# Order of the transition MLP's second layer and the involution's first projection on the tensor engine, with fewer warm-up matmuls

A Trainium2 kernel in raw Bass, reviewed for correctness before it was run.

## The reference

~~~python
import numpy as np
import jax
import jax.numpy as jnp
def _softmax(x, axis=-1):
    return jax.nn.softmax(x, axis=axis)
def _gelu(x):
    return jax.nn.gelu(x, approximate=True)
def _silu(x):
    return jax.nn.silu(x)
def _sigmoid(x):
    return jax.nn.sigmoid(x)
def _layernorm(x, axis=-1, eps=1e-05):
    m = jnp.mean(x, axis=axis, keepdims=True)
    v = jnp.var(x, axis=axis, keepdims=True)
    return (x - m) / jnp.sqrt(v + eps)
def _scatter_add(tgt, idx, src, axis=0):
    return tgt.at[idx].add(src)
def _segment_sum(src, seg, n):
    return jax.ops.segment_sum(src, seg, n)
kernel_name = 'mk_conv_seq_d2_conv_nhwc128_r4_c4fa64'
def setup_inputs(seed: int=0):
    np.random.seed(seed)
    _w = jnp.asarray
    def _rec_inputs():
        import jax
        import jax.numpy as jnp
        _gk = jax.random.key(seed)
        x = 7.22e-05 + 1 * jax.random.normal(jax.random.fold_in(_gk, 1), (1, 64, 64, 32), jnp.float32)
        return x
    x = _rec_inputs()
    def _L0_conv_setup():
        import jax, jax.numpy as jnp
        import numpy as np
        B, N, CZ, CH, CA, H, TN = (1, 64, 32, 32, 32, 4, 4)
        def _ln(x, w, b, eps=1e-05):
            m = jnp.mean(x, axis=-1, keepdims=True)
            v = jnp.mean(jnp.square(x - m), axis=-1, keepdims=True)
            return (x - m) * jax.lax.rsqrt(v + eps) * w + b
        def _tri_mul(z, lnw, lnb, apw, apb, agw, agb, bpw, bpb, bgw, bgb, gw, gb, lnow, lnob, zw, zb, outgoing):
            x = _ln(z, lnw, lnb)
            a = jax.nn.sigmoid(x @ agw + agb) * (x @ apw + apb)
            b = jax.nn.sigmoid(x @ bgw + bgb) * (x @ bpw + bpb)
            eq = 'bikc,bjkc->bijc' if outgoing else 'bkic,bkjc->bijc'
            t = jnp.einsum(eq, a, b)
            t = _ln(t, lnow, lnob) @ zw + zb
            return t * jax.nn.sigmoid(x @ gw + gb)
        def _tri_att(z, lnw, lnb, qw, kw, vw, bw, gw, gb, ow, ob):
            Bz, I, J, _ = z.shape
            x = _ln(z, lnw, lnb)
            bias = jnp.einsum('bijc,ch->bhij', x, bw)[:, None]
            q = (x @ qw).reshape(Bz, I, J, H, CA).transpose(0, 1, 3, 2, 4) / np.float32(np.sqrt(CA))
            k = (x @ kw).reshape(Bz, I, J, H, CA).transpose(0, 1, 3, 2, 4)
            v = (x @ vw).reshape(Bz, I, J, H, CA).transpose(0, 1, 3, 2, 4)
            a = jnp.einsum('bihqc,bihkc->bihqk', q, k) + bias
            p = jax.nn.softmax(a, axis=-1)
            o = jnp.einsum('bihqk,bihkc->bihqc', p, v).transpose(0, 1, 3, 2, 4).reshape(Bz, I, J, H * CA)
            o = o * jax.nn.sigmoid(x @ gw + gb)
            return o @ ow + ob
        key = jax.random.key(seed)
        ks = iter(jax.random.split(key, 16))
        def rn(shape, s=0.02):
            return jax.random.normal(next(ks), shape, dtype=jnp.float32) * s
        d = {'z': jax.random.normal(next(ks), (B, N, N, CZ), dtype=jnp.float32)}
        d['tm_ln_in_w'] = jnp.ones((2, CZ))
        d['tm_ln_in_b'] = jnp.zeros((2, CZ))
        for nm, shp in [('ap', (2, CZ, CH)), ('ag', (2, CZ, CH)), ('bp', (2, CZ, CH)), ('bg', (2, CZ, CH)), ('g', (2, CZ, CZ)), ('zo', (2, CH, CZ))]:
            d[f'tm_{nm}_w'] = rn(shp)
            d[f'tm_{nm}_b'] = jnp.zeros((2, shp[-1]))
        d['tm_lnout_w'] = jnp.ones((2, CH))
        d['tm_lnout_b'] = jnp.zeros((2, CH))
        d['ta_ln_w'] = jnp.ones((2, CZ))
        d['ta_ln_b'] = jnp.zeros((2, CZ))
        d['ta_q_w'] = rn((2, CZ, H * CA))
        d['ta_k_w'] = rn((2, CZ, H * CA))
        d['ta_v_w'] = rn((2, CZ, H * CA))
        d['ta_b_w'] = rn((2, CZ, H))
        d['ta_g_w'] = rn((2, CZ, H * CA))
        d['ta_g_b'] = jnp.zeros((2, H * CA))
        d['ta_o_w'] = rn((2, H * CA, CZ))
        d['ta_o_b'] = jnp.zeros((2, CZ))
        d['pt_ln_w'] = jnp.ones((CZ,))
        d['pt_ln_b'] = jnp.zeros((CZ,))
        d['pt_1_w'] = rn((CZ, TN * CZ))
        d['pt_1_b'] = jnp.zeros((TN * CZ,))
        d['pt_2_w'] = rn((TN * CZ, CZ))
        d['pt_2_b'] = jnp.zeros((CZ,))
        return d
    _L0_conv_all = _L0_conv_setup()
    _L0_conv_in = {k: v for k, v in _L0_conv_all.items() if k in ('tm_ln_in_w', 'tm_ln_in_b', 'tm_ap_w', 'tm_ap_b', 'tm_ag_w', 'tm_ag_b', 'tm_bp_w', 'tm_bp_b', 'tm_bg_w', 'tm_bg_b', 'tm_g_w', 'tm_g_b', 'tm_lnout_w', 'tm_lnout_b', 'tm_zo_w', 'tm_zo_b', 'ta_ln_w', 'ta_ln_b', 'ta_q_w', 'ta_k_w', 'ta_v_w', 'ta_b_w', 'ta_g_w', 'ta_g_b', 'ta_o_w', 'ta_o_b', 'pt_ln_w', 'pt_ln_b', 'pt_1_w', 'pt_1_b', 'pt_2_w', 'pt_2_b')}
    del _L0_conv_all
    def _L1_conv_setup():
        import jax, jax.numpy as jnp
        import numpy as np
        K = 5
        G = 8
        BN_EPS = 0.001
        key = jax.random.key(seed)
        ks = jax.random.split(key, 4)
        B, H, W, C = (8, 16, 16, 32)
        r = 4
        Cr = C // r
        x = jax.random.normal(ks[0], (B, H, W, C), jnp.float32)
        w1 = jax.random.normal(ks[1], (C, Cr), jnp.float32) * 0.05
        b1 = jnp.zeros((Cr,), jnp.float32)
        gamma = jnp.ones((Cr,), jnp.float32)
        beta = jnp.zeros((Cr,), jnp.float32)
        mean = jnp.zeros((Cr,), jnp.float32)
        var = jnp.ones((Cr,), jnp.float32)
        w2 = jax.random.normal(ks[2], (Cr, K * K * G), jnp.float32) * 0.05
        b2 = jnp.zeros((K * K * G,), jnp.float32)
        return dict(x=x, w1=w1, b1=b1, gamma=gamma, beta=beta, mean=mean, var=var, w2=w2, b2=b2)
    _L1_conv_all = _L1_conv_setup()
    _L1_conv_in = {k: v for k, v in _L1_conv_all.items() if k in ('w1', 'b1', 'gamma', 'beta', 'mean', 'var', 'w2', 'b2')}
    del _L1_conv_all
    return {'x': x, 'L0_conv_tm_ln_in_w': _L0_conv_in['tm_ln_in_w'], 'L0_conv_tm_ln_in_b': _L0_conv_in['tm_ln_in_b'], 'L0_conv_tm_ap_w': _L0_conv_in['tm_ap_w'], 'L0_conv_tm_ap_b': _L0_conv_in['tm_ap_b'], 'L0_conv_tm_ag_w': _L0_conv_in['tm_ag_w'], 'L0_conv_tm_ag_b': _L0_conv_in['tm_ag_b'], 'L0_conv_tm_bp_w': _L0_conv_in['tm_bp_w'], 'L0_conv_tm_bp_b': _L0_conv_in['tm_bp_b'], 'L0_conv_tm_bg_w': _L0_conv_in['tm_bg_w'], 'L0_conv_tm_bg_b': _L0_conv_in['tm_bg_b'], 'L0_conv_tm_g_w': _L0_conv_in['tm_g_w'], 'L0_conv_tm_g_b': _L0_conv_in['tm_g_b'], 'L0_conv_tm_lnout_w': _L0_conv_in['tm_lnout_w'], 'L0_conv_tm_lnout_b': _L0_conv_in['tm_lnout_b'], 'L0_conv_tm_zo_w': _L0_conv_in['tm_zo_w'], 'L0_conv_tm_zo_b': _L0_conv_in['tm_zo_b'], 'L0_conv_ta_ln_w': _L0_conv_in['ta_ln_w'], 'L0_conv_ta_ln_b': _L0_conv_in['ta_ln_b'], 'L0_conv_ta_q_w': _L0_conv_in['ta_q_w'], 'L0_conv_ta_k_w': _L0_conv_in['ta_k_w'], 'L0_conv_ta_v_w': _L0_conv_in['ta_v_w'], 'L0_conv_ta_b_w': _L0_conv_in['ta_b_w'], 'L0_conv_ta_g_w': _L0_conv_in['ta_g_w'], 'L0_conv_ta_g_b': _L0_conv_in['ta_g_b'], 'L0_conv_ta_o_w': _L0_conv_in['ta_o_w'], 'L0_conv_ta_o_b': _L0_conv_in['ta_o_b'], 'L0_conv_pt_ln_w': _L0_conv_in['pt_ln_w'], 'L0_conv_pt_ln_b': _L0_conv_in['pt_ln_b'], 'L0_conv_pt_1_w': _L0_conv_in['pt_1_w'], 'L0_conv_pt_1_b': _L0_conv_in['pt_1_b'], 'L0_conv_pt_2_w': _L0_conv_in['pt_2_w'], 'L0_conv_pt_2_b': _L0_conv_in['pt_2_b'], 'L1_conv_w1': _L1_conv_in['w1'], 'L1_conv_b1': _L1_conv_in['b1'], 'L1_conv_gamma': _L1_conv_in['gamma'], 'L1_conv_beta': _L1_conv_in['beta'], 'L1_conv_mean': _L1_conv_in['mean'], 'L1_conv_var': _L1_conv_in['var'], 'L1_conv_w2': _L1_conv_in['w2'], 'L1_conv_b2': _L1_conv_in['b2']}
def reference(x, L0_conv_tm_ln_in_w, L0_conv_tm_ln_in_b, L0_conv_tm_ap_w, L0_conv_tm_ap_b, L0_conv_tm_ag_w, L0_conv_tm_ag_b, L0_conv_tm_bp_w, L0_conv_tm_bp_b, L0_conv_tm_bg_w, L0_conv_tm_bg_b, L0_conv_tm_g_w, L0_conv_tm_g_b, L0_conv_tm_lnout_w, L0_conv_tm_lnout_b, L0_conv_tm_zo_w, L0_conv_tm_zo_b, L0_conv_ta_ln_w, L0_conv_ta_ln_b, L0_conv_ta_q_w, L0_conv_ta_k_w, L0_conv_ta_v_w, L0_conv_ta_b_w, L0_conv_ta_g_w, L0_conv_ta_g_b, L0_conv_ta_o_w, L0_conv_ta_o_b, L0_conv_pt_ln_w, L0_conv_pt_ln_b, L0_conv_pt_1_w, L0_conv_pt_1_b, L0_conv_pt_2_w, L0_conv_pt_2_b, L1_conv_w1, L1_conv_b1, L1_conv_gamma, L1_conv_beta, L1_conv_mean, L1_conv_var, L1_conv_w2, L1_conv_b2):
    import jax
    import jax.numpy as jnp
    def _L0_conv_ref(z, tm_ln_in_w, tm_ln_in_b, tm_ap_w, tm_ap_b, tm_ag_w, tm_ag_b, tm_bp_w, tm_bp_b, tm_bg_w, tm_bg_b, tm_g_w, tm_g_b, tm_lnout_w, tm_lnout_b, tm_zo_w, tm_zo_b, ta_ln_w, ta_ln_b, ta_q_w, ta_k_w, ta_v_w, ta_b_w, ta_g_w, ta_g_b, ta_o_w, ta_o_b, pt_ln_w, pt_ln_b, pt_1_w, pt_1_b, pt_2_w, pt_2_b):
        import jax, jax.numpy as jnp
        import numpy as np
        B, N, CZ, CH, CA, H, TN = (1, 64, 32, 32, 32, 4, 4)
        def _ln(x, w, b, eps=1e-05):
            m = jnp.mean(x, axis=-1, keepdims=True)
            v = jnp.mean(jnp.square(x - m), axis=-1, keepdims=True)
            return (x - m) * jax.lax.rsqrt(v + eps) * w + b
        def _tri_mul(z, lnw, lnb, apw, apb, agw, agb, bpw, bpb, bgw, bgb, gw, gb, lnow, lnob, zw, zb, outgoing):
            x = _ln(z, lnw, lnb)
            a = jax.nn.sigmoid(x @ agw + agb) * (x @ apw + apb)
            b = jax.nn.sigmoid(x @ bgw + bgb) * (x @ bpw + bpb)
            eq = 'bikc,bjkc->bijc' if outgoing else 'bkic,bkjc->bijc'
            t = jnp.einsum(eq, a, b)
            t = _ln(t, lnow, lnob) @ zw + zb
            return t * jax.nn.sigmoid(x @ gw + gb)
        def _tri_att(z, lnw, lnb, qw, kw, vw, bw, gw, gb, ow, ob):
            Bz, I, J, _ = z.shape
            x = _ln(z, lnw, lnb)
            bias = jnp.einsum('bijc,ch->bhij', x, bw)[:, None]
            q = (x @ qw).reshape(Bz, I, J, H, CA).transpose(0, 1, 3, 2, 4) / np.float32(np.sqrt(CA))
            k = (x @ kw).reshape(Bz, I, J, H, CA).transpose(0, 1, 3, 2, 4)
            v = (x @ vw).reshape(Bz, I, J, H, CA).transpose(0, 1, 3, 2, 4)
            a = jnp.einsum('bihqc,bihkc->bihqk', q, k) + bias
            p = jax.nn.softmax(a, axis=-1)
            o = jnp.einsum('bihqk,bihkc->bihqc', p, v).transpose(0, 1, 3, 2, 4).reshape(Bz, I, J, H * CA)
            o = o * jax.nn.sigmoid(x @ gw + gb)
            return o @ ow + ob
        def tm(zz, i, outgoing):
            return _tri_mul(zz, tm_ln_in_w[i], tm_ln_in_b[i], tm_ap_w[i], tm_ap_b[i], tm_ag_w[i], tm_ag_b[i], tm_bp_w[i], tm_bp_b[i], tm_bg_w[i], tm_bg_b[i], tm_g_w[i], tm_g_b[i], tm_lnout_w[i], tm_lnout_b[i], tm_zo_w[i], tm_zo_b[i], outgoing)
        def ta(zz, i):
            return _tri_att(zz, ta_ln_w[i], ta_ln_b[i], ta_q_w[i], ta_k_w[i], ta_v_w[i], ta_b_w[i], ta_g_w[i], ta_g_b[i], ta_o_w[i], ta_o_b[i])
        z = z + tm(z, 0, True)
        z = z + tm(z, 1, False)
        z = z + ta(z, 0)
        zt = jnp.swapaxes(z, 1, 2)
        zt = zt + ta(zt, 1)
        z = jnp.swapaxes(zt, 1, 2)
        x = _ln(z, pt_ln_w, pt_ln_b)
        z = z + (jax.nn.relu(x @ pt_1_w + pt_1_b) @ pt_2_w + pt_2_b)
        return z
    def _L1_conv_ref(x, w1, b1, gamma, beta, mean, var, w2, b2):
        import jax, jax.numpy as jnp
        import numpy as np
        K = 5
        G = 8
        BN_EPS = 0.001
        B, H, W, C = x.shape
        pad = (K - 1) // 2
        z = jnp.einsum('bhwc,cd->bhwd', x, w1) + b1
        z = gamma * (z - mean) / jnp.sqrt(var + BN_EPS) + beta
        z = jax.nn.relu(z)
        kern = jnp.einsum('bhwd,dk->bhwk', z, w2) + b2
        kern = kern.reshape(B, H, W, K * K, G)
        xp = jnp.pad(x, ((0, 0), (pad, pad), (pad, pad), (0, 0)))
        patches = jnp.stack([xp[:, i:i + H, j:j + W, :] for i in range(K) for j in range(K)], axis=3)
        patches = patches.reshape(B, H, W, K * K, C // G, G)
        out = jnp.einsum('bhwpg,bhwpng->bhwng', kern, patches)
        return out.reshape(B, H, W, C)
    def _gn(v, G=32, eps=1e-05):
        B_, H_, W_, C_ = v.shape
        g = v.reshape(B_, H_, W_, G, C_ // G)
        m = jnp.mean(g, axis=(1, 2, 4), keepdims=True)
        s = jnp.var(g, axis=(1, 2, 4), keepdims=True)
        return ((g - m) / jnp.sqrt(s + eps)).reshape(v.shape)
    def _ln_c(v, eps=1e-06):
        m = jnp.mean(v, axis=-1, keepdims=True)
        s = jnp.var(v, axis=-1, keepdims=True)
        return (v - m) / jnp.sqrt(s + eps)
    def _ln_t(v, eps=1e-05):
        m = jnp.mean(v, axis=-1, keepdims=True)
        s = jnp.var(v, axis=-1, keepdims=True)
        return (v - m) / jnp.sqrt(s + eps)
    def _to_tokens(v):
        B_, H_, W_, C_ = v.shape
        return v.reshape(B_, H_ * W_, C_)
    def _from_tokens(t, like):
        return t.reshape(like.shape)
    x = _L0_conv_ref(x, L0_conv_tm_ln_in_w, L0_conv_tm_ln_in_b, L0_conv_tm_ap_w, L0_conv_tm_ap_b, L0_conv_tm_ag_w, L0_conv_tm_ag_b, L0_conv_tm_bp_w, L0_conv_tm_bp_b, L0_conv_tm_bg_w, L0_conv_tm_bg_b, L0_conv_tm_g_w, L0_conv_tm_g_b, L0_conv_tm_lnout_w, L0_conv_tm_lnout_b, L0_conv_tm_zo_w, L0_conv_tm_zo_b, L0_conv_ta_ln_w, L0_conv_ta_ln_b, L0_conv_ta_q_w, L0_conv_ta_k_w, L0_conv_ta_v_w, L0_conv_ta_b_w, L0_conv_ta_g_w, L0_conv_ta_g_b, L0_conv_ta_o_w, L0_conv_ta_o_b, L0_conv_pt_ln_w, L0_conv_pt_ln_b, L0_conv_pt_1_w, L0_conv_pt_1_b, L0_conv_pt_2_w, L0_conv_pt_2_b)
    x = _L1_conv_ref(x, L1_conv_w1, L1_conv_b1, L1_conv_gamma, L1_conv_beta, L1_conv_mean, L1_conv_var, L1_conv_w2, L1_conv_b2)
    return x
_drawn_inputs = setup_inputs
def setup_inputs(seed=0):
    import zlib
    import numpy as np
    out = dict(_drawn_inputs(seed))
    spreads = {'L0_conv_tm_ln_in_w': (1.0, 0.6),
     'L0_conv_tm_ln_in_b': (0.0, 0.519),
     'L0_conv_tm_ap_b': (0.0, 0.1),
     'L0_conv_tm_ag_b': (0.0, 2.0),
     'L0_conv_tm_bp_b': (0.0, 0.1),
     'L0_conv_tm_bg_b': (0.0, 2.0),
     'L0_conv_tm_g_b': (0.0, 0.8),
     'L0_conv_tm_lnout_w': (1.0, 0.6),
     'L0_conv_tm_lnout_b': (0.0, 0.8),
     'L0_conv_tm_zo_b': (0.0, 0.1),
     'L0_conv_ta_ln_w': (1.0, 0.6),
     'L0_conv_ta_ln_b': (0.0, 0.8),
     'L0_conv_ta_g_b': (0.0, 0.8),
     'L0_conv_ta_o_b': (0.0, 0.1),
     'L0_conv_pt_ln_w': (1.0, 0.6),
     'L0_conv_pt_ln_b': (0.0, 0.8),
     'L0_conv_pt_1_b': (0.0, 0.682),
     'L0_conv_pt_2_b': (0.0, 0.1),
     'L1_conv_b1': (0.0, 0.1),
     'L1_conv_gamma': (1.0, 0.2),
     'L1_conv_beta': (0.0, 0.1),
     'L1_conv_mean': (0.0, 0.1),
     'L1_conv_var': (1.0, 0.2),
     'L1_conv_b2': (0.0, 0.1)}
    factors = {'L0_conv_tm_ag_w': 8.0,
     'L0_conv_tm_bg_w': 8.0,
     'L0_conv_tm_g_w': 7.869,
     'L0_conv_ta_q_w': 8.0,
     'L0_conv_ta_k_w': 8.0,
     'L0_conv_ta_v_w': 8.0,
     'L0_conv_ta_b_w': 8.0,
     'L0_conv_ta_g_w': 8.0,
     'L0_conv_ta_o_w': 8.0,
     'L0_conv_pt_1_w': 3.752,
     'L0_conv_pt_2_w': 2.723}
    for name, (base, spread) in spreads.items():
        noise = np.random.default_rng([zlib.crc32(name.encode()), seed]).standard_normal(out[name].shape)
        drawn = base * np.exp(spread * noise) if base else spread * noise
        out[name] = jnp.asarray(drawn.astype(out[name].dtype))
    for name, factor in factors.items():
        out[name] = (out[name] * factor).astype(out[name].dtype)
    return out
~~~

## The kernel before

This version passed the check below.

Parts that the change does not touch are left out, as marked.

~~~python
from contextlib import ExitStack
import concourse.bass as bass
from concourse import mybir
ALU = mybir.AluOpType
ACT = mybir.ActivationFunctionType
F32 = mybir.dt.float32
F32R = mybir.dt.float32r
AX_X = mybir.AxisListType.X
N = 64
C = 32
GB = 128 // C
RB = N // GB
F = RB * N
HALF = F // 2
HB = RB // 2
H = 4
CH = C // 2
TAPS = 25
KS = 5
PAD = KS // 2
G8 = 8
PW = N + 2 * PAD
PH = RB + 2 * PAD
VEC = {}
# ... lines 25 to 34 left out
NVEC = VEC["b2"] + TAPS
TAW = 2 * 128 + GB * H + C
CONST = ("center", "mean", "ident", "bdscale", "pair")
def build_program(nc, z_rows, z_cols, vecs, consts, selrow, tm_w, tm_rows, ta_w, ta_qk, pt_w, inv_w1, inv_w2, out):
    with ExitStack() as ctx:
        def sb(name, cols, dt=F32, parts=128):
            return ctx.enter_context(nc.sbuf_tensor(name, [parts, cols], dt))
        signals = {}
        NORMS = ("tm0_ln", "tm0_lng", "tm0_lno", "tm1_ln", "tm1_lno", "ta0_ln", "ta1_ln", "pt_ln")
        RAISES = {"abproj": 8, "abtanh": 8, "ab": 8, "t": 4, "tB_act": 1, "tB_dve": 1, "bhi": 1, "braw": 32, "bias_hop": 16,
# ... lines 45 to 56 left out
        def sig(name):
            name = shared(name)[0]
            if name not in signals:
                signals[name] = ctx.enter_context(nc.semaphore(name))
# ... lines 61 to 63 left out
        psum = ctx.enter_context(nc.psum_tensor("psum", [128, 8 * HALF], F32))
        bank = [psum[:, i * HALF:(i + 1) * HALF] for i in range(8)]
        z0R = sb("z0R", F)
        z0T = sb("z0T", F)
        vec = sb("vec", NVEC)
        cst = sb("cst", 128 * len(CONST))
        selraw = sb("selraw", 128, parts=2)
        tmw = sb("tmw", 2 * 768)
        taw = sb("taw", 2 * TAW)
        ptw = sb("ptw", 4 * 128 + C)
        ivw1 = sb("ivw1", 128)
        def V(name):
            return vec[:, VEC[name]:VEC[name] + 1]
        def K(name):
            i = CONST.index(name)
            return cst[:, 128 * i:128 * i + 128]
        halfgb = sb("halfgb", 4)
        selr = sb("selr", 128, F32R, parts=2)
        rows = sb("rows", 2 * 512, F32R, parts=2)
        pairr = sb("pairr", 128, F32R)
        wyh = sb("wyh", 2 * H * 128)
        wohalf = sb("wohalf", 2 * C)
        wvg = sb("wvg", 2 * 256, F32R)
        bnscale = sb("bnscale", 4)
        folded = sb("folded", 3)
        w2s = sb("w2s", TAPS * 128, F32R)
        xstack = sb("xstack", GB * F, F32R)
        Y = sb("Y", H * F)
        xbd = sb("xbd", RB * 128)
        vals = sb("vals", 8 * HALF)
        gth = sb("gth", GB * F)
        og = sb("og", GB * F)
        braw = sb("braw", H * N)
        bhi = sb("bhi", H * N, F32R)
        bst = sb("bst", 2 * H * N, F32R)
        mx = sb("mx", 16 * 8)
        rsum = sb("rsum", 16 * 8)
        rinv = sb("rinv", 16 * 8)
        NE = 4
        soft = sb("soft", 8 * HALF)
        E_ = [soft[:, i * HALF:(i + 1) * HALF] for i in range(NE)]
        PN = [soft[:, i * HALF:(i + 1) * HALF] for i in (4, 5)]
        PT = [soft[:, i * HALF:(i + 1) * HALF] for i in (6, 7)]
        lnroom = sb("lnroom", 4 * F)
        sq, logv, rstd, xn = [[room[:, i * F:(i + 1) * F] for room in (lnroom, Y)] for i in range(4)]
        x = sb("x", F)
        y = sb("y", F)
        gate = sb("gate", F)
        gateR = sb("gateR", F)
        th = sb("th", F)
        xg = gateR
        xhi, xlo = th[:, :].bitcast(F32R), gateR[:, :].bitcast(F32R)
        wvghi = xstack[:, 0:512]
        abth = soft[:, 4 * HALF:5 * HALF]
        ab = xbd
        tP = og[0:64, 0:2 * F]
        tB = og[:, 2 * F:3 * F]
        upd = og[:, 3 * F:4 * F]
        brow = y[0:16, :]
        avout = [y[:, i * 256:(i + 1) * 256] for i in range(2)]
        z1T = sb("z1T", F)
        z1R = sb("z1R", F)
        z2R = sb("z2R", F)
        z2T, z4T, z3T = z0R, z0T, z1R
        perm = [vals[:, 0:F], vals[:, F:2 * F], gate]
        arrive = [vals[:, 2 * F:3 * F], vals[:, 3 * F:4 * F], z1T]
        qk = soft[0:32, 0:2 * 2 * H * 128]
        rowraw = gate[0:2, :]
        rowhi = th[0:2, :].bitcast(F32R)
        ivw2raw = gth[:, 0:TAPS * 128]
        w2hi = Y[:, 0:TAPS * 128].bitcast(F32R)
        hid = [og[:, i * HALF:(i + 1) * HALF] for i in range(8)]
        xpad = soft[:, 0:PH * PW]
        zr = og[:, 2 * F:3 * F]
        zhi = og[:, 3 * F:4 * F].bitcast(F32R)
        zst = sb("zst", F, F32R)
        NPROD, NSUM = 8, 4
        prod = [gth[:, i * F:(i + 1) * F] for i in range(4)] + [vals[:, i * F:(i + 1) * F] for i in range(4)]
        psums = [lnroom[:, i * F:(i + 1) * F] for i in range(NSUM)]
        res = Y[:, 0:F]
        hop = [nc.dram_tensor(f"hop{i}", (128, F), F32, kind="Internal").ap() for i in range(3)]
        bias_hop = [nc.dram_tensor(f"bias_hop{i}", (GB * H, F), F32, kind="Internal").ap() for i in range(2)]
        def half(buf, ch):
            return buf[:, ch * HALF:(ch + 1) * HALF]
        def raw_cols(ap):
            return ap.rearrange("p (n r g) -> p n g r", n=HB, g=GB)
        def sorted_cols(ap):
            return ap.rearrange("p (n g r) -> p n g r", n=HB, g=GB)
        xpad_v = xpad[:, :].rearrange("p (a b) -> p a b", b=PW)
        def window(ch, dr, dn):
            r0 = PAD + HB * ch + dr
            return xpad_v[:, r0:r0 + HB, PAD + dn:PAD + dn + N]
        def rows8(ap):
            return ap.rearrange("p (a b) -> p a b", b=N)
        TILES = 16
        LAG_P, LAG_A = 3, 4
        def tile_of(t):
            return t // 8, 2 * (t % 8)
        YBANKS = ((2, 3, 6, 7), (0, 1, 4, 5))
        FILL_STEPS = ((), (), (), ("v0", "g0"), ("v1", "g2"), ("v2",), ("v3", "g1"), ("v4", "g3"), ("v5",),
                      ("v6", "g4"), ("v7", "g6"), ("g5",), ("g7",))
        OUT_PARTS = {True: ((0, 2, 0, RB, 8), (2, GB, 0, HB, 12), (2, GB, HB, RB, TILES)),
                     False: ((0, 2, 0, HB, 4), (0, 2, HB, RB, 8), (2, GB, 0, HB, 12), (2, GB, HB, RB, TILES))}
        OUT_STEPS = {True: (16, 18, None), False: (16, 17, 18, None)}
        FILL = [k for step in FILL_STEPS for k in step]
        def filled(kind):
            return FILL.index(kind) + 1
        def opened(kind):
            return [k for k in FILL if k[0] == "g"].index(kind) + 1
        TAP_ORDER = sorted(range(TAPS), key=lambda p: (p % KS != PAD, p))
        HEAD_SINGLES, PAIRS = 1, 12
        SUMS = [(i,) for i in range(HEAD_SINGLES)]
        SUMS += [(HEAD_SINGLES + 2 * i, HEAD_SINGLES + 2 * i + 1) for i in range(PAIRS)]
        SUMS += [(i,) for i in range(HEAD_SINGLES + 2 * PAIRS, TAPS)]
        def term_of(tap):
            return [tap in taps for taps in SUMS].index(True)
        def kern_banks(i):
            return psum[:, (2 + 2 * (i % 3)) * HALF:(4 + 2 * (i % 3)) * HALF]
        WARM_START, WARM_LN, WARM_HOP, WARM_HEAD = 3, 5, 4, 2
        WARM_TAIL, WARM_END = (0, 0, 0, 0), 2
        WARM_STEP = [1 if t in (3, 4, 5) else 0 for t in range(TILES + LAG_P)]
        WARM_TRIANGLE, WARM_KERNEL = 2, 6
        LN = {
            "tm0_ln": (z0R, x, 0, (0, 1), (2, 3), "tm0_lnin", "eps5"),
            "tm0_lng": (z0T, xg, 1, (0, 1), (2, 3), "tm0_lnin", "eps5"),
            "tm0_lno": (tB, y, 0, (6, 7), (4, 5), "tm0_lnout", "eps5x16"),
            "tm1_ln": (upd, x, 0, (0, 1), (2, 3), "tm1_lnin", "eps5"),
            "tm1_lno": (tB, y, 0, (0, 1), (4, 5), "tm1_lnout", "eps5x16"),
            "ta0_ln": (upd, x, 0, (0, 1), (2, 3), "ta0_ln", "eps5"),
            "ta1_ln": (z3T, x, 0, (0, 1), (2, 3), "ta1_ln", "eps5"),
            "pt_ln": (z4T, x, 0, (0, 1), (2, 3), "pt", "eps5"),
        }
        LN_OF_SUM = ("tm1_ln", "ta0_ln")
        LN_BIAS_FOLDED = ("tm0_lno", "tm1_lno", "pt_ln")
        block = ctx.enter_context(nc.Block())
        @block.sync
        def _(sp):
            sp.dma_start(cst[:, 0:256], consts[:, 0:256]).then_inc(sig("in_stats"), 16)
            for ch in range(2):
                sp.dma_start(half(z0R, ch), z_rows[:, ch * HALF:(ch + 1) * HALF]).then_inc(sig(f"in_z0R_{ch}"), 16)
            sp.dma_start(vec[:, :], vecs).then_inc(sig("in_vec"), 16)
            sp.dma_start(cst[:, 256:], consts[:, 256:]).then_inc(sig("in_const"), 16)
            sp.dma_start(tmw[:, :], tm_w).then_inc(sig("in_tmw"), 16)
            sp.dma_start(z0T[:, :], z_cols).then_inc(sig("in_z0T"), 16)
            def relayout(i, name):
                sp.wait_ge(sig(f"{name}_permuted"), at(f"{name}_permuted", 1))
                sp.dma_start(hop[i][:, :], perm[i][:, :]).then_inc(sig(f"{name}_hop"), 16)
                sp.wait_ge(sig(f"{name}_hop"), at(f"{name}_hop", 16))
                for g in range(GB):
                    sp.dma_start(arrive[i][g * C:(g + 1) * C, :].rearrange("c (s f) -> c s f", s=GB),
                                 hop[i][:, g * RB * RB:(g + 1) * RB * RB].rearrange("(s c) f -> c s f", s=GB),
                                 ).then_inc(sig(f"{name}_arrived"), 16)
            relayout(0, "z1")
            relayout(1, "gate1")
            relayout(2, "z2")
            def stack(st, parts, blocks=range(GB)):
                for part in parts:
                    src, ready = (xhi, "xhi") if part < 2 else (xlo, "xlo")
                    sp.wait_ge(sig(f"{st}_{ready}"), at(f"{st}_{ready}", 1))
                    for g in blocks:
                        sp.dma_start(xstack[part * C:(part + 1) * C, g * F:(g + 1) * F].bitcast(F32),
                                     src[g * C:(g + 1) * C, :].bitcast(F32)).then_inc(sig(f"{st}_xstacked"), 16)
            def attention(st, s):
                stack(st, (0,), (0, 1))
                sp.wait_ge(sig(f"{st}_brow"), at(f"{st}_brow", 2))
                sp.dma_start(bias_hop[s][:, :], brow).then_inc(sig(f"{st}_bias_hop"), 16)
                stack(st, (0,), (2, 3))
                sp.wait_ge(sig(f"{st}_bias_hop"), at(f"{st}_bias_hop", 16))
                for part in range(2):
                    sp.dma_start(braw[part * N:(part + 1) * N, :].rearrange("q (h k) -> q h k", h=H),
                                 bias_hop[s].rearrange("(h g) (r k) -> (g r) h k", h=H, k=N)).then_inc(sig(f"{st}_braw"), 16)
                stack(st, (1, 2, 3))
            attention("ta0", 0)
            attention("ta1", 1)
            sp.wait_ge(sig("pt_z"), at("pt_z", 2))
            sp.dma_start(xpad_v[C:128, 0:PAD, :], xpad_v[0:128 - C, RB:RB + PAD, :]).then_inc(sig("halo"), 16)
            sp.dma_start(xpad_v[0:128 - C, PAD + RB:PH, :], xpad_v[C:128, PAD:2 * PAD, :]).then_inc(sig("halo"), 16)
            for ch in range(2):
                sp.wait_ge(sig("inv_result"), at("inv_result", ch + 1))
                sp.dma_start(out[:, ch * HALF:(ch + 1) * HALF], half(res, ch)).then_inc(sig("stored"), 16)
            sp.wait_ge(sig("stored"), at("stored", 32))
        @block.gpsimd
        def _(pool):
            pool.dma_start(selraw[:, :], selrow).then_inc(sig("in_rows"), 16)
            pool.dma_start(rowraw[:, :], tm_rows).then_inc(sig("in_rows"), 16)
            pool.dma_start(qk[:, :], ta_qk).then_inc(sig("in_qk"), 16)
            pool.dma_start(taw[:, :], ta_w).then_inc(sig("in_taw"), 16)
            pool.dma_start(ptw[:, :], pt_w).then_inc(sig("in_ptw"), 16)
            pool.dma_start(ivw1[:, :], inv_w1).then_inc(sig("in_ivw1"), 16)
            pool.dma_start(ivw2raw, inv_w2).then_inc(sig("in_ivw2"), 16)
            def permute(i, name, src, ready):
                pool.wait_ge(sig(ready), at(ready, 2))
                pool.tensor_copy(perm[i][:, :].rearrange("p (g n r) -> p r g n", g=GB, n=RB),
                                 src[:, :].rearrange("p (r g n) -> p r g n", g=GB, n=RB)).then_inc(sig(f"{name}_permuted"), 1)
            def settle(i, name, dst, is_gate=False):
                pool.wait_ge(sig(f"{name}_arrived"), at(f"{name}_arrived", 16 * GB))
                src = arrive[i][:, :].rearrange("p (s r n) -> p r s n", s=GB, n=RB)
                dst = dst[:, :].rearrange("p (r s n) -> p r s n", s=GB, n=RB)
                if is_gate:
                    op = pool.tensor_scalar(dst, src, 0.5, 0.5, ALU.mult, ALU.add)
                else:
                    op = pool.tensor_copy(dst, src)
                op.then_inc(sig(f"{name}_settled"), 1)
            permute(0, "z1", z1T, "tm0_z")
            permute(1, "gate1", th, "tm1_gtanh")
            settle(0, "z1", z1R)
            settle(1, "gate1", gateR, is_gate=True)
            def attention(st):
                for t in range(TILES + LAG_A):
                    if t < TILES:
                        pool.wait_ge(sig(f"{st}_rinv"), at(f"{st}_rinv", t + 1))
                        if t >= 2:
                            pool.wait_ge(sig(f"{st}_ptrans"), at(f"{st}_ptrans", t - 1))
                        pool.tensor_tensor(
                            PN[t % 2][:, :].rearrange("p (a k) -> p a k", k=N),
                            E_[t % NE][:, :].rearrange("p (a k) -> p a k", k=N),
                            rinv[:, 8 * t:8 * t + 8].unsqueeze(2).broadcast_to([128, 8, N]), ALU.mult,
                        ).then_inc(sig(f"{st}_probs"), 1)
                    if t >= LAG_A:
                        u = t - LAG_A
                        gp, r = tile_of(u)
                        pos = slice(r * N, (r + 2) * N)
                        pair = slice(2 * gp, 2 * gp + 2)
                        pool.wait_ge(sig(f"{st}_opened"), at(f"{st}_opened", opened(f"g{2 * (2 * gp + 1) + r // HB}")))
                        pool.wait_ge(sig(f"{st}_avout"), at(f"{st}_avout", u + 1))
                        pool.tensor_tensor(
                            og[:, :].rearrange("p (g f) -> p g f", g=GB)[:, pair, pos],
                            gth[:, :].rearrange("p (g f) -> p g f", g=GB)[:, pair, pos],
                            avout[u % 2][:, :].rearrange("p (g f) -> p g f", g=2), ALU.mult).then_inc(sig(f"{st}_og"), 1)
            permute(2, "z2", z2R, "tm1_z")
            settle(2, "z2", z2T)
            attention("ta0")
            attention("ta1")
            pool.wait_ge(sig("ta1_probs"), at("ta1_probs", TILES))
            pool.memset(xpad[:, :], 0.0).then_inc(sig("xpad_zero"), 1)
            for i in range(PAIRS):
                j = HEAD_SINGLES + i
                pool.wait_ge(sig("inv_prod"), SUMS[j][1] + 1)
                if i >= NSUM:
                    pool.wait_ge(sig("inv_acc"), j - NSUM + 1)
                pool.tensor_tensor(psums[i % NSUM], prod[SUMS[j][0] % NPROD], prod[SUMS[j][1] % NPROD], ALU.add).then_inc(sig("inv_sum"), 1)
        @block.scalar
# ... lines 306 to 641 left out
        def _(pe):
            mm = nc.tensor.matmul
            def keep_warm(b, n, operand=cst):
                for _ in range(n):
                    mm(bank[b][:, 0:256], operand[:, 0:128], operand[:, 0:256], start=True, stop=True, skip_group_check=True)
# ... lines 647 to 661 left out
            def layer_norm(name, waits, warm=None):
                centre(name, waits)
                variance(name)
                if warm is None:
                    warm = WARM_LN - 1 if name in LN_BIAS_FOLDED else WARM_LN
                keep_warm(2 if name.endswith("lno") else 4, warm)
            pe.wait_ge(sig("blank"), at("blank", 1))
            keep_warm(4, WARM_START, sq[0])
            pe.wait_ge(sig("in_stats"), at("in_stats", 16))
            layer_norm("tm0_ln", ([("in_z0R_0", 16)], [("in_z0R_1", 16)]), 0)
# ... lines 672 to 705 left out
            def triangle_back(st, s, in_gap=None):
                if st == "tm0":
                    pe.wait_ge(sig("tm0_lng_logv"), at("tm0_lng_logv", 2))
                keep_warm(2, WARM_TRIANGLE)
                pe.wait_ge(sig(f"{st}_tP_act"), at(f"{st}_tP_act", 2))
                pe.wait_ge(sig(f"{st}_tP_dve"), at(f"{st}_tP_dve", 2))
# ... lines 712 to 746 left out
            def attention(st, s, swap, ln_waits):
# ... lines 748 to 754 left out
                    for h in range(H):
                        if ch == 1 and YBANKS[ch][h] >= 4:
                            pe.wait_ge(sig(f"{st}_brow"), at(f"{st}_brow", YBANKS[ch][h] - 3))
                        mm(bank[YBANKS[ch][h]], wyh[:, s * 512 + h * 128:s * 512 + (h + 1) * 128], half(x, ch),
                           start=True, stop=True).then_inc(sig(f"{st}_yproj"), 1)
                def fill(kind):
                    m, n = FILL.index(kind), int(kind[1])
                    if m >= 2:
                        pe.wait_ge(sig(f"{st}_fill_act"), at(f"{st}_fill_act", m - 1))
                    b = bank[6 + m % 2]
                    pe.wait_ge(sig("wvg_ready"), at("wvg_ready", 1))
                    pe.wait_ge(sig(f"{st}_xstacked"), at(f"{st}_xstacked", 16 * GB * 4))
                    if kind[0] == "v":
                        for g in range(GB):
                            x0 = g * F + 2 * n * N
                            last = mm(b[:, 128 * g:128 * g + 128], xstack[:, x0:x0 + 128], wvg[:, s * 256:s * 256 + 128],
                                      start=True, stop=True)
                    else:
                        last = mm(b, wvg[:, s * 256 + 128:s * 256 + 256], xstack[:, n * HALF:(n + 1) * HALF], start=True, stop=True)
                    last.then_inc(sig(f"{st}_fill"), 1)
                pe.wait_ge(sig(f"{st}_y_act"), at(f"{st}_y_act", 4))
                pe.wait_ge(sig(f"{st}_y_dve"), at(f"{st}_y_dve", 4))
                pe.wait_ge(sig(f"{st}_xbd"), at(f"{st}_xbd", 2))
                keep_warm(7, WARM_HOP)
                pe.wait_ge(sig(f"{st}_bst"), at(f"{st}_bst", 2))
                pe.wait_ge(sig("pair_ready"), at("pair_ready", 1))
                pe.wait_ge(sig(f"{st}_brow"), at(f"{st}_brow", 2))
                def out_projection(t):
                    if t not in OUT_STEPS[swap]:
                        return
                    g0, g1, r0, r1, tiles = OUT_PARTS[swap][OUT_STEPS[swap].index(t)]
                    gs, rs = slice(g0, g1), slice(r0, r1)
                    pe.wait_ge(sig("wo_ready"), at("wo_ready", 2))
                    pe.wait_ge(sig(f"{st}_og"), at(f"{st}_og", tiles))
                    pe.wait_ge(sig(f"{st}_fill_act"), at(f"{st}_fill_act", len(FILL)))
                    for ch in range(2):
                        for b in range(GB):
                            o = bank[6 + ch][C * b:C * b + C, :]
                            if swap:
                                q = og[:, :].rearrange("p (g r q) -> p q g r", g=GB, r=RB)[:, b * RB + ch * HB:b * RB + (ch + 1) * HB, gs, rs]
                                o = o.rearrange("p (q g r) -> p q g r", g=GB, r=RB)[:, :, gs, rs]
                            elif gs.start <= b < gs.stop and rs.start <= ch * HB < rs.stop:
                                q = og[:, b * F + ch * HALF:b * F + (ch + 1) * HALF]
                            else:
                                continue
                            last = mm(o, wohalf[:, s * C:(s + 1) * C], q, start=True, stop=True, skip_group_check=True)
                        if g1 == GB and (t is None if swap else r0 == ch * HB):
                            last.then_inc(sig(f"{st}_oproj"), 1)
                for t in range(TILES + LAG_A):
                    if t < TILES:
                        gp, r0 = tile_of(t)
                        if t >= 2:
                            pe.wait_ge(sig(f"{st}_shifted"), at(f"{st}_shifted", t - 1))
                        b = bank[t % 2]
                        mm(b, pairr[:, :], bst[:, :], start=True, stop=False, skip_group_check=True)
                        for i2 in range(2):
                            r = r0 + i2
                            last = mm(b.rearrange("p (h a k) -> p h a k", h=H, a=2)[:, :, i2, :],
                                      xbd[64 * gp:64 * gp + 64, r * 128:(r + 1) * 128],
                                      Y[64 * gp:64 * gp + 64, :].rearrange("p (h f) -> p h f", h=H)[:, :, r * N:(r + 1) * N],
                                      start=False, stop=True, skip_group_check=True)
                        last.then_inc(sig(f"{st}_scores"), 1)
                    if t < LAG_P:
                        keep_warm(4, WARM_HEAD)
                    if t < len(FILL_STEPS):
                        for kind in FILL_STEPS[t]:
                            fill(kind)
                    if LAG_P <= t < TILES + LAG_P:
                        u = t - LAG_P
                        if u >= 2:
                            pe.wait_ge(sig(f"{st}_PT"), at(f"{st}_PT", u - 1))
                        keep_warm(2 + u % 2, WARM_STEP[t])
                        pe.wait_ge(sig(f"{st}_probs"), at(f"{st}_probs", u + 1))
                        for k in range(4):
                            last = nc.tensor.transpose(bank[2 + u % 2][:, 128 * k:128 * k + 128],
                                                       PN[u % 2][:, 128 * k:128 * k + 128], K("ident"))
                        last.then_inc(sig(f"{st}_ptrans"), 1)
                    if t >= LAG_A:
                        u = t - LAG_A
                        gp, r0 = tile_of(u)
                        if t >= TILES:
                            pe.wait_ge(sig(f"{st}_shifted"), at(f"{st}_shifted", TILES))
                            keep_warm(0, WARM_TAIL[t - TILES])
                        pe.wait_ge(sig(f"{st}_PT"), at(f"{st}_PT", u + 1))
                        pe.wait_ge(sig(f"{st}_fill_act"), at(f"{st}_fill_act", filled(f"v{u % 8}")))
                        if u >= 1:
                            pe.wait_ge(sig(f"{st}_avout"), at(f"{st}_avout", u))
                        for i2 in range(2):
                            for g2 in range(2):
                                for h in range(H):
                                    v0 = ((u % 8) * GB + 2 * gp + g2) * 128 + h * C
                                    p0 = h * 128 + g2 * 64
                                    o0 = g2 * 64
                                    last = mm(bank[4 + i2][C * h:C * h + C, o0:o0 + 64], vals[64 * i2:64 * i2 + 64, v0:v0 + C],
                                              PT[u % 2][64 * i2:64 * i2 + 64, p0:p0 + 64], start=True, stop=True, skip_group_check=True)
                        last.then_inc(sig(f"{st}_av"), 1)
                    out_projection(t)
                keep_warm(0, WARM_END)
                out_projection(None)
            attention("ta0", 0, True, ([("tm1_upd", 1)], [("tm1_upd", 2)]))
            attention("ta1", 1, False, ([("ta0_z", 1)], [("ta0_z", 2)]))
            layer_norm("pt_ln", ([("ta1_z", 1)], [("ta1_z", 2)]))
            pe.wait_ge(sig("in_ptw"), at("in_ptw", 16))
            def hidden(ns):
                for n in ns:
                    pe.wait_ge(sig("pt_ln_x"), at("pt_ln_x", n // 4 + 1))
                    if n >= 4:
                        pe.wait_ge(sig("pt_hdve" if n % 2 else "pt_hact"), (n - 4) // 2 + 1)
                    mm(bank[4 + n % 4], ptw[:, (n % 4) * 128:(n % 4 + 1) * 128], half(x, n // 4), start=True, stop=True,
                       ).then_inc(sig("pt_hproj"), 1)
            def second_layer(ch):
                pe.wait_ge(sig("pt_hact"), 2 * ch + 2)
                pe.wait_ge(sig("pt_hdve"), 2 * ch + 2)
                for g in range(GB):
                    last = mm(bank[ch][C * g:C * g + C, :], ptw[:, 512:512 + C], hid[4 * ch + g], start=True, stop=True,
                              skip_group_check=True)
                last.then_inc(sig("pt_hused"), 1)
            hidden((0, 1, 2, 3, 4))
            second_layer(0)
            hidden((5, 6, 7))
            keep_warm(3, 2)
            second_layer(1)
            pe.wait_ge(sig("in_ivw1"), at("in_ivw1", 16))
            for ch in range(2):
                pe.wait_ge(sig("pt_z"), at("pt_z", ch + 1))
                mm(rows8(bank[2 + ch][:, :]), ivw1[:, :], window(ch, 0, 0), start=True, stop=True).then_inc(sig("inv_zproj"), 1)
            keep_warm(4, WARM_KERNEL)
            pe.wait_ge(sig("w2_ready"), at("w2_ready", 1))
            pe.wait_ge(sig("inv_zr"), 2)
            LAG = 2
            kern = 0
            for j in range(len(SUMS) + LAG):
                while kern < TAPS and (j >= len(SUMS) or kern <= SUMS[j][-1]):
                    p = TAP_ORDER[kern]
                    if kern >= 3:
                        pe.wait_ge(sig("inv_prod"), kern - 2)
                    for ch in range(2):
                        pe.wait_ge(sig("inv_zst"), ch + 1)
                        last = mm(half(kern_banks(kern), ch), w2s[:, p * 128:(p + 1) * 128], half(zst, ch), start=True, stop=True)
                    last.then_inc(sig("inv_kern"), 1)
                    kern += 1
                if j < LAG:
                    continue
                taps = SUMS[j - LAG]
                if len(taps) == 2:
                    pe.wait_ge(sig("inv_sum"), j - LAG - HEAD_SINGLES + 1)
                    term = psums[(j - LAG - HEAD_SINGLES) % NSUM]
                else:
                    pe.wait_ge(sig("inv_prod"), taps[0] + 1)
                    term = prod[taps[0] % NPROD]
                for ch in range(2):
                    last = mm(bank[ch], K("ident"), half(term, ch), start=(j == LAG), stop=(j == len(SUMS) + LAG - 1))
                last.then_inc(sig("inv_acc"), 1)
def kernel(**inputs):
    import numpy as np
    import concourse.bacc as bacc
    from concourse.bass_utils import run_bass_kernel_spmd
    a = {k.replace("L0_conv_", "").replace("L1_conv_", "inv_"): np.asarray(v) for k, v in inputs.items()}
    f4 = a["x"].dtype
    def blocked(m):
        return np.ascontiguousarray(m.reshape(GB, RB, N, C).transpose(0, 3, 1, 2).reshape(128, F))
    def diag(w):
        o = np.zeros((GB, C, GB, w.shape[1]), f4)
        for g in range(GB):
            o[g, :, g] = w
        return o.reshape(128, -1)
    def rep(v):
        return np.tile(v, (GB,) + (1,) * (v.ndim - 1))
    z = a["x"][0]
    vecs = np.zeros((128, NVEC), f4)
    def put(name, v):
        vecs[:, VEC[name]] = v
    def zparts(v):
        return np.tile(v, 128 // G8)
    p = np.arange(128)
    for s in range(2):
        put(f"tm{s}_lnin_w", rep(a["tm_ln_in_w"][s])); put(f"tm{s}_lnin_b", rep(a["tm_ln_in_b"][s]))
        put(f"tm{s}_lnout_w", rep(a["tm_lnout_w"][s])); put(f"tm{s}_lnout_b", rep(a["tm_lnout_b"][s]))
        put(f"fold_tm{s}", rep(a["tm_zo_b"][s])); put(f"tm{s}_gb", rep(a["tm_g_b"][s]))
        put(f"ta{s}_ln_w", rep(a["ta_ln_w"][s])); put(f"ta{s}_ln_b", rep(a["ta_ln_b"][s]))
        put(f"ta{s}_ob", rep(a["ta_o_b"][s])); put(f"ta{s}_gb", a["ta_g_b"][s])
    put("pt_w", rep(a["pt_ln_w"])); put("pt_b", rep(a["pt_ln_b"]))
    put("fold_pt", a["pt_1_b"]); put("pt_b2", rep(a["pt_2_b"]))
    for n, k in (("bn_b1", "inv_b1"), ("bn_gamma", "inv_gamma"), ("bn_beta", "inv_beta"), ("bn_mean", "inv_mean"), ("bn_var", "inv_var")):
        put(n, zparts(a[k]))
    put("eps5", 1e-5); put("eps5x16", 16e-5); put("eps3", 1e-3)
    put("mask_g0", (p // C) % 2 == 0); put("mask_g1", (p // C) % 2 == 1)
    put("lo_z", -1.0 * ((p // G8) % 4 >= 2))
    put("lo_w", -1.0 * ((p // G8) % 2 == 1))
    put("lo_q", -1.0 * ((p // C) % 2 == 1))
    put("lo_pair", -1.0 * (p >= N))
    put("lo_row", -1.0 * (p % 2 == 1))
    vecs[:, VEC["b2"]:VEC["b2"] + TAPS] = np.tile(a["inv_b2"].reshape(TAPS, G8).T, (128 // G8, 1))
    eye = np.eye(128, dtype=f4)
    mean = diag(np.full((C, C), 1.0 / C, f4))
    pair = (p[:, None] % N == p[None, :] % N).astype(f4)
    bdscale = diag(np.full((C, C), 1.0 / np.sqrt(C), f4))
    consts = np.concatenate([{"ident": eye, "center": eye - mean, "mean": mean, "bdscale": bdscale, "pair": pair}[k] for k in CONST], 1)
    selrow = np.ones((2, 128), f4)
    tm_w, tm_rows = [], []
    for s in range(2):
        def columns(w):
            halves = [w[k][..., CH * ch:CH * ch + CH] for kinds in (("ap", "bp"), ("ag", "bg")) for ch in range(2) for k in kinds]
            return np.concatenate(halves, -1)
        tm_w.append(diag(columns({k: a[f"tm_{k}_w"][s] for k in ("ap", "bp", "ag", "bg")})))
        tm_w += [diag(a["tm_g_w"][s]), diag(a["tm_zo_w"][s])]
        row = np.tile(columns({k: a[f"tm_{k}_b"][s] for k in ("ap", "bp", "ag", "bg")}), GB)
        tm_rows.append(np.stack([row, row]))
    ta_w, ta_qk = [], []
    for s in range(2):
        ta_w.append(rep(a["ta_v_w"][s]))
        pair_w = diag(a["ta_b_w"][s]).reshape(128, GB, H).transpose(0, 2, 1).reshape(128, GB * H)
        ta_w += [rep(a["ta_g_w"][s]), pair_w, a["ta_o_w"][s]]
        for k in ("ta_k_w", "ta_q_w"):
            w = a[k][s].reshape(C, H, C).transpose(2, 1, 0)
            ta_qk.append(np.tile(w[:, :, None, :], (1, 1, GB, 1)).reshape(C, H * 128))
    w2 = a["inv_w2"].reshape(G8, TAPS, G8)
    w2s = np.zeros((GB, 4, G8, TAPS, GB, 4, G8), f4)
    for g in range(GB):
        w2s[g, :, :, :, g] = w2[None, :, :, None, :]
    w1s = np.zeros((GB, C, GB, 4, G8), f4)
    for g in range(GB):
        w1s[g, :, g] = a["inv_w1"][:, None, :]
    arrays = {
        "z_rows": blocked(z), "z_cols": blocked(z.transpose(1, 0, 2)), "vecs": vecs, "consts": consts, "selrow": selrow,
        "tm_w": np.concatenate(tm_w, 1), "tm_rows": np.concatenate(tm_rows, 1),
        "ta_w": np.concatenate(ta_w, 1), "ta_qk": np.concatenate(ta_qk, 1),
        "pt_w": np.concatenate([diag(a["pt_1_w"]), a["pt_2_w"]], 1),
        "inv_w1": w1s.reshape(128, 128), "inv_w2": w2s.reshape(128, TAPS * 128),
    }
    nc = bacc.Bacc("TRN2", target_bir_lowering=False, num_devices=1)
    args = []
    for name, v in arrays.items():
        arrays[name] = np.ascontiguousarray(v)
        args.append(nc.dram_tensor(name, v.shape, F32, kind="ExternalInput").ap())
    args.append(nc.dram_tensor("result", (128, F), F32, kind="ExternalOutput").ap())
    build_program(nc, *args)
    r = run_bass_kernel_spmd(nc, [arrays], core_ids=[0]).results[0]["result"]
    return np.ascontiguousarray(r.reshape(GB, C, RB, N).transpose(3, 0, 2, 1).reshape(1, N, N, C))
~~~

## The change

The involution's reduction matmul for the first half needs only the first half of the transition output, so it is issued as soon as `pt_z` reaches 1, ahead of the transition's second layer for the second half. The projection then fills a gap on the tensor engine that two filler matmuls used to fill. Those fillers are dropped, and the warm-up before the per-tap kernel matmuls shrinks from six to four. The arithmetic is unchanged.

~~~diff
--- before.py
+++ after.py
@@ -181,9 +181,9 @@
             return psum[:, (2 + 2 * (i % 3)) * HALF:(4 + 2 * (i % 3)) * HALF]
         WARM_START, WARM_LN, WARM_HOP, WARM_HEAD = 3, 5, 4, 2
         WARM_TAIL, WARM_END = (0, 0, 0, 0), 2
         WARM_STEP = [1 if t in (3, 4, 5) else 0 for t in range(TILES + LAG_P)]
-        WARM_TRIANGLE, WARM_KERNEL = 2, 6
+        WARM_TRIANGLE, WARM_KERNEL = 2, 4
         LN = {
             "tm0_ln": (z0R, x, 0, (0, 1), (2, 3), "tm0_lnin", "eps5"),
             "tm0_lng": (z0T, xg, 1, (0, 1), (2, 3), "tm0_lnin", "eps5"),
             "tm0_lno": (tB, y, 0, (6, 7), (4, 5), "tm0_lnout", "eps5x16"),
@@ -871,12 +871,12 @@
                 last.then_inc(sig("pt_hused"), 1)
             hidden((0, 1, 2, 3, 4))
             second_layer(0)
             hidden((5, 6, 7))
-            keep_warm(3, 2)
-            second_layer(1)
             pe.wait_ge(sig("in_ivw1"), at("in_ivw1", 16))
             for ch in range(2):
+                if ch == 1:
+                    second_layer(1)
                 pe.wait_ge(sig("pt_z"), at("pt_z", ch + 1))
                 mm(rows8(bank[2 + ch][:, :]), ivw1[:, :], window(ch, 0, 0), start=True, stop=True).then_inc(sig("inv_zproj"), 1)
             keep_warm(4, WARM_KERNEL)
             pe.wait_ge(sig("w2_ready"), at("w2_ready", 1))
~~~

## The check

The check is the build for the chip, then a run in the instruction-level simulator with its race detector on. The run must end, and the outputs must be finite and agree with the reference within bounds. The ways it can end:

A. it passes
B. a data race: two accesses to the same memory (SBUF, PSUM or DRAM) that nothing orders, a PSUM bank conflict among them
C. a semaphore race: a wait that different increments can meet, or an increment or clear that is not ordered with a wait and can change what the wait sees
D. deadlock or hang: instructions wait on each other for ever, whether the build finds the cycle, the simulator stops, or the run times out
E. NaN or inf turns up in an output or on the way
F. wrong values: finite, but they differ from the reference by more than the check allows
G. a read of memory that was never written or still holds another tile's data, or an access out of bounds
H. the build refuses the kernel: no space, an operand or instruction that the hardware rules do not allow, or a check of the builder such as low-precision accumulation
I. the chip stops the program with an error

## The review, before the run

The sizes are F = 1024 and HALF = 512. The old PE order was `second_layer(1)`, projection 0, projection 1. The new order is projection 0, `second_layer(1)`, projection 1. Everything that relied on `second_layer(1)` preceding projection 0 must be checked again.

**Deadlock.** Projection 0 waits for `pt_z` 1, which needs `second_layer(0)` and that is already issued. All eight `hidden` matmuls are issued before the new wait. Their own waits (`pt_hact` and `pt_hdve` up to 2) do not depend on `second_layer(1)`. `pt_z` 2 needs `pt_hused` 2, and `second_layer(1)` is issued before PE waits for it. No cycle is visible.

**PSUM.**
- Bank 2 is written by projection 0 under the same `pt_z` 1 wait as before. The `pt_ln` variance reads of banks 2 and 3 end before `pt_ln_x`.
- Bank 1 is written by `second_layer(1)`, and its earlier user was the `pt_ln` centring.
- `keep_warm(4, WARM_KERNEL)` writes bank 4. It still follows `second_layer(1)`, which waits for `pt_hact` 4 and `pt_hdve` 4, so the evacuation of hidden chunk 4 is done.
- The tap banks 4 to 7 are covered by the same waits.
- Accumulator banks 0 and 1 are reused after `pt_z` 2.
- Dropping `keep_warm(3, 2)` removes only writes that nobody reads.

**xpad.** `window(0, 0, 0)` reads interior rows of the first half, which `pt_z` 1 covers. The halo DMAs write rows outside that window.

**Counts.** `pt_hused`, `inv_zproj` and `pt_z` keep two increments each. Only the relative order of `inv_zproj` 1 and `pt_hused` 2 changes.

**SBUF aliasing in `og` deserves the least trust.**
- `hid = [og[:, i * HALF:(i + 1) * HALF] for i in range(8)]` covers columns 0 to 4095.
- `zr = og[:, 2 * F:3 * F]` is columns 2048 to 3071, exactly `hid[4]` and `hid[5]`.
- `zhi = og[:, 3 * F:4 * F]` is `hid[6]` and `hid[7]`.
- `second_layer(1)` reads `hid[4 * ch + g]`, which is `hid[4]` to `hid[7]`.

In the old order, `inv_zproj` 1 was raised by a matmul issued after those reads. An engine that waited for `inv_zproj` 1 and wrote the first half of `zr` was therefore ordered behind them, with no further wait needed.

In the new order `inv_zproj` 1 is raised before the four reads. A consumer released by it evacuates bank 2 into columns 2048 to 2559, which is `hid[4]`, while PE may still be reading `hid[4]` for g = 0. The first half of `zhi` (columns 3072 to 3583) likewise lands on `hid[6]`. Neither `pt_hact` nor `pt_hdve` helps, because they order the writing of `hid`, not its reading by PE.

The remaining protection would be in the consumer, whose body is not shown.
- If DVE writes `zr` after producing `pt_z` 2, then `pt_hused` 2 orders it.
- If ScalarE writes it, as a Relu with the batch-norm scale and bias straight from PSUM, nothing visible makes it wait for `pt_hused` 2 or `pt_z` 2.

ScalarE is the natural engine for that step, while the residual sum behind `pt_z` is a two-tensor add that suits DVE. The old order made such a wait unnecessary, and the diff adds none and does not move `zr`. The Trainium skill's architecture page says that engines are independent and ordered only through semaphores.

**Values.** PE probably reads `hid[4]` before the evacuation overwrites it, so the numbers could still be right. A race detector needs only the missing order. The formulas, shapes and dtypes are unchanged.

Chances: A 23%, B 66%, C 2%, D 3%, E 1%, F 3%, G 1%, H 1%, I 0%.

Forecast: B

## The result

The version failed with a data race.

~~~text
RaceCondition: Single-core race (core 0)
WRITE(og) without proper synchronization with prior op READ(og) which is PE instruction #1126, but this WRITE is only synchronized with PE instructions through #1125.
Prior Instruction I-3151 :  PE Matmult wait:S[pt_hdve]>=4 out=[dt.float32@psum_set+512:[[4096, 32], [1, 512]]] in=[dt.float32@og_set+2048:[[4096, 128], [1, 512]], dt.float32@ptw_set+512:[[544, 128], [1, 32]]] start_tensor_calc=True stop_tensor_calc=True tile_size=(128, 32) tile_position=(0, 0) 
Current Instruction I-913 : ACT Activation wait:S[inv_zproj]>=1 out=[dt.float32@og_set+2048:[[4096, 128], [1, 512]]] in=[dt.float32@psum_set+1024:[[4096, 128], [1, 512]], dt.float32@bnscale_set+3:[[4, 128], [1, 1]], dt.float32@bnscale_set+2:[[4, 128], [1, 1]], 0] func=ActivationFunctionType.Relu  update:S[inv_zr]++1
~~~

## The repair

A later version passed the same check. Against the failing version:

~~~diff
--- before.py
+++ after.py
@@ -128,20 +128,20 @@
         perm = [vals[:, 0:F], vals[:, F:2 * F], gate]
         arrive = [vals[:, 2 * F:3 * F], vals[:, 3 * F:4 * F], z1T]
         qk = soft[0:32, 0:2 * 2 * H * 128]
         rowraw = gate[0:2, :]
         rowhi = th[0:2, :].bitcast(F32R)
         ivw2raw = gth[:, 0:TAPS * 128]
         w2hi = Y[:, 0:TAPS * 128].bitcast(F32R)
         hid = [og[:, i * HALF:(i + 1) * HALF] for i in range(8)]
         xpad = soft[:, 0:PH * PW]
-        zr = og[:, 2 * F:3 * F]
-        zhi = og[:, 3 * F:4 * F].bitcast(F32R)
+        zr = x
+        zhi = gateR[:, :].bitcast(F32R)
         zst = sb("zst", F, F32R)
         NPROD, NSUM = 8, 4
         prod = [gth[:, i * F:(i + 1) * F] for i in range(4)] + [vals[:, i * F:(i + 1) * F] for i in range(4)]
         psums = [lnroom[:, i * F:(i + 1) * F] for i in range(NSUM)]
         res = Y[:, 0:F]
         hop = [nc.dram_tensor(f"hop{i}", (128, F), F32, kind="Internal").ap() for i in range(3)]
         bias_hop = [nc.dram_tensor(f"bias_hop{i}", (GB * H, F), F32, kind="Internal").ap() for i in range(2)]
         def half(buf, ch):
             return buf[:, ch * HALF:(ch + 1) * HALF]
~~~

## Why

**The fault.** The change moves projection 0 ahead of `second_layer(1)` on PE, while the involution's scratch still lies over that layer's input.

- `hid = [og[:, i * HALF:(i + 1) * HALF] for i in range(8)]` puts `hid[4]` at `og` columns 2048 to 2559.
- `zr = og[:, 2 * F:3 * F]` starts at column 2 × 1024 = 2048, so its first half is the same bytes as `hid[4]`.
- `zhi = og[:, 3 * F:4 * F]` starts at column 3072, so it covers `hid[6]` and `hid[7]`.

**How the message arises.** The new loop issues, for `ch` = 0, a wait for `pt_z` 1 and then the matmul into bank 2 that raises `inv_zproj` to 1. For `ch` = 1 it first calls `second_layer(1)`, whose four matmuls read `hid[4 * ch + g]`, that is `hid[4]` to `hid[7]`.

The tool's two instructions fit this.
- The prior one is a PE matmul that waits for `S[pt_hdve]>=4` (2 × 1 + 2). It reads `og_set+2048` and `ptw_set+512` and writes 32 partitions at `psum_set+512`, which is bank 1. This is the g = 0 matmul of `second_layer(1)`.
- The current one is an ACT Relu that waits for `S[inv_zproj]>=1`, reads `psum_set+1024` (bank 2) and writes 512 columns at `og_set+2048`. This is the first half of `zr`.

`inv_zproj` 1 comes from projection 0, which now precedes that read, so it orders nothing after itself. The tool says so: the write "is only synchronized with PE instructions through #1125", while the read is #1126.

In the version before, `second_layer(1)` preceded projection 0. The same semaphore value then stood behind all four reads, and no wait on `pt_hused` was needed.

**The repair.** Both changed lines move scratch out of `og`.

- `zr = x` removes the reported overlap. `x` is read on PE by the `hidden` matmuls, `half(x, n // 4)`. All eight are issued before projection 0, so `inv_zproj` 1 stands behind every one of them.
- `zhi = gateR[:, :].bitcast(F32R)` removes the same overlap on `hid[6]` and `hid[7]`. The tool stopped at its first report, so no run shows that a write to `zhi` would have raced. The last earlier use of `gateR` that is visible is `xlo`. The stacking DMAs read it, and PE waits for all of them in `fill`, at `at(f"{st}_xstacked", 16 * GB * 4)`.

This is a cure and not a silencing. The new PE order stays, and the write no longer touches bytes that a later PE instruction reads. The later version passed the same check.

**Unrelated lines.** `WARM_KERNEL` going from 6 to 4 and the loss of `keep_warm(3, 2)` have no part in it. Those matmuls read `cst` and write banks 4 and 3, and the repair does not restore them.

**Not settled.** The runs do not show whether the simulated values were wrong, nor which engine writes `zhi` and what it waits for. They also do not show whether moving `zr` alone would have passed.

## On a chip

It may do harm. The Trainium skill's architecture page says that engines run in parallel and are ordered only by semaphores, so if PE stalls on `pt_hdve` 4 after projection 0, ScalarE may overwrite `hid[4]` and `second_layer(1)` would sum wrong values. Whether and how often that would happen rests on code left out above and on timing that nothing shown measures.

## The review in hindsight

The review was right in letter, buffer and mechanism. The deciding step was to ask what the old order had guaranteed without a wait: "In the old order, `inv_zproj` 1 was raised by a matmul issued after those reads." Together with the column arithmetic that puts `zr` on `hid[4]` and `hid[5]`, this gives the pair the tool reported, down to the g = 0 read and a ScalarE Relu from bank 2.

It also marked its one open point correctly: the consumer's body is left out above, so the engine and its waits could only be inferred. The tool confirmed a Relu on ACT that waits for `inv_zproj` 1.

One statement was weaker than it sounds: "PE probably reads `hid[4]` before the evacuation overwrites it". The g = 0 read is itself gated by `pe.wait_ge(sig("pt_hdve"), 2 * ch + 2)`, which comes after projection 0. Whether PE can stall there while ScalarE is already released depends on code left out above; nothing shown rules such a stall out or bounds it. The forecast did not depend on it.

## What to carry to other kernels

When an instruction that raises a semaphore is moved earlier on its engine, list what the old position put behind that value: every read and write between the new place and the old one, and every access that the engine's waits between the two places covered, loses the order against the waiters that this value gave it. Then look up what each waiter, what follows it on its engine, and whatever waits in turn on those, reads and writes: compare the writes with those reads and writes, and the reads with those writes, through every alias of the same tensor, and in PSUM count any two accesses of different engines to one bank and quadrant as overlapping. If they overlap and nothing else orders them, add a wait, or move the scratch as the repair here did, and then check that the earlier readers and writers of the new buffer, on every engine, are ordered before the new write.
